# A change to a kernel

A Trainium2 kernel in Tile for eight cores. Each change is traced through the code before it is run; then its result is given, and at the end why.

## The inputs

From the reference program:

~~~python
kernel_name = 'mk_conv_seq_d2_conv_nchw128_r2_251faa'
~~~

The reference program's inputs, by name, type and shape, before any split over the cores:

~~~text
x: bfloat16 [8, 64, 64, 64]
L0_conv_k_td: bfloat16 [9, 64, 64]
L0_conv_k_dt: bfloat16 [9, 64, 64]
L0_conv_k_lr: bfloat16 [9, 64, 64]
L0_conv_k_rl: bfloat16 [9, 64, 64]
L1_conv_w_fc1: bfloat16 [16, 64]
L1_conv_ln1_w: bfloat16 [16]
L1_conv_ln1_b: bfloat16 [16]
L1_conv_w_fc2: bfloat16 [1600, 16]
L1_conv_ln2_w: bfloat16 [64]
L1_conv_ln2_b: bfloat16 [64]
L1_conv_w_expand: bfloat16 [256, 64]
L1_conv_w_shrink: bfloat16 [64, 256]
L1_conv_grn_gamma: bfloat16 [256]
L1_conv_grn_beta: bfloat16 [256]
~~~

## The kernel

This version passes the check below.

~~~python
import contextlib
from concourse import bass, mybir
from concourse.libnrt import PhysicalAddress, get_dma_mask_from_physical, logical_to_physical_core_id
from concourse.masks import make_identity
F32 = mybir.dt.float32
BF = mybir.dt.bfloat16
ALU = mybir.AluOpType
ACT = mybir.ActivationFunctionType
AX = mybir.AxisListType
CHUNKS = [(256 * j, 256) for j in range(8)]
ORDER = """
A.0.0.0 A.0.0.1 A.0.0.2 A.0.1.0 A.0.1.1 A.0.1.2 Bz.0 A.1.0.0 Bs.0 A.1.0.1 A.1.0.2 Cz.0 A.1.1.0 Cs.0 u2.0 A.1.1.1
A.1.1.2 Bz.1 A.2.0.0 A.2.0.1 A.2.0.2 ve.0 Bs.1 A.2.1.0 A.2.1.1 A.2.1.2 Cz.1 Cs.1 mx.0 pw.0 u2.1 A.3.0.0 A.3.0.1 D.0
ve.1 A.3.0.2 Bz.2 Bs.2 Cz.2 A.3.1.0 zn.0 Cs.2 A.3.1.1 u2.2 A.3.1.2 Bz.3 E.0.0 E.0.1 Bs.3 mx.1 pw.1 ve.2 D.1 A.4.0.0
Cz.3 A.4.0.1 A.4.0.2 GE.0.0 zn.1 mx.2 A.4.1.0 pw.2 GE.0.1 Cs.3 Sd.0.0.0 u2.3 A.4.1.1 A.4.1.2 E.1.0 Sp.0.1.3 ve.3 E.1.1
Bz.4 Bs.4 D.2 Sd.0.1.3 Cz.4 Sr.0.1.3 GE.1.0 Cs.4 A.5.0.0 u2.4 A.5.0.1 A.5.0.2 A.5.1.0 mx.3 A.5.1.1 A.5.1.2 GE.1.1 zn.2
ve.4 E.2.0 E.2.1 Sd.1.0.0 Bz.5 pw.3 Bs.5 D.3 Cz.5 GE.2.0 Cs.5 H.3 u2.5 mx.4 pw.4 zn.3 E.3.0 D.4 Sp.2.0.4 GE.2.1 E.3.1
H.3 ve.5 Sa.2.0.4 mx.5 GE.3.0 Sd.1.1.0 zn.4 GE.3.1 E.4.0 pw.5 Sp.3.0.5 GE.4.0 Sd.2.1.0 Sr.2.0.4 D.5 E.4.1 Sp.4.0.5
zn.5 Sd.3.1.0 E.5.0 Sr.3.0.5 GE.4.1 GE.5.0 E.5.1 H.6 GE.5.1 Sd.4.1.0 Sp.5.0.3 Sr.4.0.5 Sd.5.0.3 Sr.5.0.3 Sa.5.1.1
"""
def input_shard_spec():
    return {"x": (("core_a", "core_b", "hbm"), None, None, None)}
def route(src_rank, arm):
    base = arm.logical - arm.logical % 8
    s = logical_to_physical_core_id(base + src_rank, arm.node_id_4, trn_type="TRN2")
    d = logical_to_physical_core_id(base, arm.node_id_4, trn_type="TRN2")
    return get_dma_mask_from_physical(s, d), PhysicalAddress.from_phys(d, node_id=arm.node_id_4)
def kernel(tc, ins, outs):
    nc = tc.nc
    ins = {k: v[tuple(slice(None) for _ in v.shape)] for k, v in ins.items()}
    out = outs[0][tuple(slice(None) for _ in range(4))]
    x = ins["x"]
    xf = x.rearrange("b c h w -> (b c) (h w)")
    with tc.sbuf_pool(name="main", bufs=1) as P, contextlib.ExitStack() as scope:
        O = P.tile([128, 2048], BF, name="O")
        every = P.tile([128, 7 * 2048], BF, name="every")
        raw = P.tile([128, 4096], BF, name="raw")
        Y = P.tile([128, 64, 36], BF, name="Y")
        Z = P.tile([128, 68, 36], BF, name="Z")
        R = P.tile([128, 32, 64], BF, name="R")
        Q = P.tile([128, 2, 34, 36], BF, name="Q")
        W = {}
        kn = ["L0_conv_k_td", "L0_conv_k_dt", "L0_conv_k_lr", "L0_conv_k_rl"]
        for n in kn:
            W[n] = P.tile([128, 5, 128], BF, name="W" + n)
        def load_w(n, e0, e1):
            k = ins[n].rearrange("t i o -> i t o")
            w = W[n][:].rearrange("p d (e o) -> p (d e) o", e=2)
            e0.dma_start(out=w[0:64, 0:9, :], in_=k)
            e1.dma_start(out=w[64:128, 1:10, :], in_=k)
        def load_x(h0, h1, e0, e1):
            e0.dma_start(out=raw[64:128, h0 * 64:h1 * 64], in_=xf[:, h0 * 64:h1 * 64])
            e1.dma_start(out=raw[0:64, h0 * 64:h1 * 64 - 1], in_=xf[:, h0 * 64 + 1:h1 * 64])
        eps = P.tile([128, 1], F32, name="eps")
        warm = P.tile([128, 1], BF, name="warm")
        w0 = W[kn[0]][:].rearrange("p d (e o) -> p (d e) o", e=2)
        nc.sync.dma_start(out=w0[0:64, 0:9, :], in_=ins[kn[0]].rearrange("t i o -> i t o"))
        load_x(0, 8, nc.scalar, nc.sync)
        pre = P.tile([128, 128], BF, name="pre")
        nc.vector.memset(pre[:], 0.0)
        nc.vector.memset(eps[:], 1e-6)
        for n in kn:
            nc.vector.memset(W[n][0:64, 4, 64:128], 0.0)
            nc.vector.memset(W[n][64:128, 0, 0:64], 0.0)
        nc.vector.memset(Y[:, :, 0:2], 0.0)
        nc.vector.memset(Y[:, :, 34:36], 0.0)
        RB = P.tile([128, 4, 36], BF, name="RB")
        nc.vector.memset(RB[:], 0.0)
        load_x(8, 64, nc.sync, nc.scalar)
        nc.scalar.activation(warm[:], eps[:], ACT.Sqrt)
        nc.gpsimd.memset(Z[:, 2:66, 0:2], 0.0)
        nc.gpsimd.memset(Z[:, 2:66, 34:36], 0.0)
        nc.gpsimd.memset(Z[:, 0:2, :], 0.0)
        nc.gpsimd.memset(Z[:, 66:68, :], 0.0)
        nc.gpsimd.memset(Q[:, :, 0, :], 0.0)
        nc.gpsimd.memset(Q[:, :, 33, :], 0.0)
        fc1 = P.tile([128, 128], BF, name="fc1")
        fst = P.tile([125, 13, 16], BF, name="fst")
        ln1 = P.tile([128, 2], BF, name="ln1")
        ln2 = P.tile([128, 2], BF, name="ln2")
        wex = P.tile([128, 2, 64], BF, name="wex")
        wsh = P.tile([128, 256], BF, name="wsh")
        for t in (fc1, ln1, ln2, wsh):
            nc.gpsimd.memset(t[:], 0.0)
        grn = P.tile([128, 2, 2], BF, name="grn")
        load_w(kn[1], nc.sync, nc.sync)
        f2 = ins["L1_conv_w_fc2"]
        nc.sync.dma_start(out=fst[:, 0:12, :], in_=f2[0:1500].rearrange("(i p) r -> p i r", p=125))
        nc.sync.dma_start(out=fst[0:100, 12, :], in_=f2[1500:1600])
        nc.sync.dma_start(out=wex[:], in_=ins["L1_conv_w_expand"].rearrange("(g p) c -> p g c", p=128))
        nc.sync.dma_start(out=wsh[0:64, :], in_=ins["L1_conv_w_shrink"])
        for p in range(2):
            nc.sync.dma_start(out=fc1[0:16, 64 * p:64 * p + 64], in_=ins["L1_conv_w_fc1"])
        for i, n in enumerate(["L1_conv_ln1_w", "L1_conv_ln1_b"]):
            nc.sync.dma_start(out=ln1[0:16, i:i + 1], in_=ins[n].rearrange("(c a) -> c a", a=1))
        for i, n in enumerate(["L1_conv_ln2_w", "L1_conv_ln2_b"]):
            nc.sync.dma_start(out=ln2[0:64, i:i + 1], in_=ins[n].rearrange("(c a) -> c a", a=1))
        for i, n in enumerate(["L1_conv_grn_gamma", "L1_conv_grn_beta"]):
            nc.sync.dma_start(out=grn[:, i, :], in_=ins[n].rearrange("(g c) -> c g", g=2))
        for n in kn[2:]:
            load_w(n, nc.sync, nc.sync)
        ident = P.tile([128, 128], BF, name="ident")
        m32 = P.tile([128, 32], BF, name="m32")
        c16 = P.tile([128, 16], BF, name="c16")
        rep = P.tile([128, 128], BF, name="rep")
        selq = P.tile([128, 4], BF, name="selq")
        bmask = P.tile([128, 128], BF, name="bmask")
        b0m = P.tile([128, 128], BF, name="b0m")
        b1m = P.tile([128, 128], BF, name="b1m")
        ones = P.tile([128, 128], F32, name="ones")
        mhalf = P.tile([128, 8], F32, name="mhalf")
        phalf = P.tile([128, 2], F32, name="phalf")
        f1c = P.tile([128, 128], F32, name="f1c")
        lnr = P.tile([128, 2], F32, name="lnr")
        fcr = P.tile([125, 13, 128], BF, name="fcr")
        Tp = P.tile([128, 64, 7, 7], BF, name="Tp")
        F = P.tile([128, 2, 3, 3, 128], BF, name="F")
        ln2f = P.tile([64, 1], F32, name="ln2f")
        mh = P.tile([128, 2, 128], BF, name="mh")
        weS = P.tile([128, 256], BF, name="weS")
        weT = P.tile([128, 256], BF, name="weT")
        weZ = P.tile([128, 2, 2, 256], BF, name="weZ")
        wsT = P.tile([128, 2, 128], BF, name="wsT")
        be = P.tile([128, 2], F32, name="be")
        bs = P.tile([128, 1], F32, name="bs")
        gam = P.tile([128, 2], F32, name="gam")
        wsg = P.tile([128, 2, 64], BF, name="wsg")
        mean4 = P.tile([128, 128], BF, name="mean4")
        onesb = P.tile([128, 128], BF, name="onesb")
        half = P.tile([128, 1], F32, name="half")
        colsum = P.tile([128, 65], F32, name="colsum")
        psum01 = P.tile([128, 1], F32, name="psum01")
        make_identity(nc, ident[:])
        nc.gpsimd.tensor_add(m32[:], ident[:, 0:32], ident[:, 32:64])
        nc.gpsimd.tensor_add(m32[:], m32[:], ident[:, 64:96])
        nc.gpsimd.tensor_add(m32[:], m32[:], ident[:, 96:128])
        nc.gpsimd.memset(c16[:], 0.0)
        nc.gpsimd.tensor_scalar(c16[0:16, :], ident[0:16, 0:16], -1.0 / 16, 1.0 / 4096, ALU.add, ALU.mult)
        for t, v in ((selq, 0.0), (bmask, 0.0), (rep, 0.0), (mh, 0.0), (weS, 0.0), (weT, 0.0), (ones, 1.0 / 64), (mean4, 1.0 / 256), (onesb, 1.0 / 64), (half, 0.5e-6), (mhalf, -0.5), (phalf, 0.5), (f1c, 0.0), (fcr, 0.0), (Tp, 0.0), (F, 0.0), (weZ, 0.0)):
            nc.gpsimd.memset(t[:], v)
        for k in range(4):
            s = slice(32 * k, 32 * k + 32)
            nc.gpsimd.memset(selq[s, k:k + 1], 1.0 / 64)
            nc.gpsimd.memset(bmask[s, s], 1.0)
            nc.gpsimd.tensor_copy(rep[0:16, 32 * k:32 * k + 16], ident[0:16, 0:16])
        for h in range(2):
            nc.gpsimd.tensor_scalar(
                mh[0:64, h, :].rearrange("p (k c) -> p k c", c=32),
                ident[0:64, 32 * h:32 * h + 32].rearrange("p (k c) -> p k c", k=1).to_broadcast([64, 4, 32]), -1.0 / 64, None, ALU.add)
        def prep(PP):
            for k in range(4):
                nc.gpsimd.tensor_copy(fcr[:, 0:12, 32 * k:32 * k + 16], fst[:, 0:12, :])
                nc.gpsimd.tensor_copy(fcr[0:100, 12, 32 * k:32 * k + 16], fst[0:100, 12, :])
                yield
            t1 = PP.tile([128, 512], F32, name="t1", tag="t")
            nc.tensor.matmul(t1[:, 0:16], fc1[:], c16[:], start=True, stop=True)
            for k in range(4):
                nc.scalar.copy(f1c[:, 32 * k:32 * k + 16], t1[:, 0:16])
            yield
            t1b = PP.tile([128, 512], F32, name="t1b", tag="t")
            nc.tensor.matmul(t1b[:, 0:2], rep[:], ln1[:], start=True, stop=True)
            nc.scalar.copy(lnr[:], t1b[:, 0:2])
            yield
            nc.gpsimd.tensor_scalar(b0m[:], bmask[:], lnr[:, 0:1], None, ALU.mult)
            nc.gpsimd.tensor_scalar(b1m[:], bmask[:], lnr[:, 1:2], None, ALU.mult)
            yield
            for k in range(4):
                tt = PP.tile([128, 512], F32, name="tt", tag="t")
                blocks = range(4 * k, min(4 * k + 4, 13))
                for j in blocks:
                    rows = 125 if j < 12 else 100
                    nc.tensor.matmul(tt[:, 125 * (j - 4 * k):125 * (j - 4 * k) + rows], fcr[0:rows, j, :], ident[0:rows, 0:rows], start=True, stop=True)
                    yield
                nch = 20 if k < 3 else 4
                nc.scalar.copy(Tp[:, 20 * k:20 * k + nch, 1:6, 1:6], tt[:, 0:25 * nch].rearrange("p (c a b) -> p c a b", a=5, b=5))
                yield
            t2 = PP.tile([128, 512], F32, name="t2", tag="t")
            nc.tensor.matmul(t2[:, 0:128], wex[:].rearrange("p g c -> p (g c)"), ident[:], start=True, stop=True)
            for g in range(2):
                nc.scalar.copy(weT[0:64, 128 * g:128 * g + 128], t2[64 * g:64 * g + 64, 0:128])
            yield
            for g in range(2):
                t3 = PP.tile([128, 512], F32, name="t3", tag="t")
                nc.tensor.matmul(t3[:, 0:64], wsh[:, 128 * g:128 * g + 128], ident[:, 0:64], start=True, stop=True)
                nc.scalar.copy(wsT[:, g, 0:64], t3[:, 0:64])
                nc.scalar.copy(wsT[:, g, 64:128], t3[:, 0:64])
                yield
            nc.scalar.copy(ln2f[:], ln2[0:64, 0:1])
            nc.scalar.mul(weS[0:64, :], weT[0:64, :], ln2f[:])
            t4 = PP.tile([128, 512], F32, name="t4", tag="t")
            for g in range(2):
                nc.tensor.matmul(t4[:, g:g + 1], weT[:, 128 * g:128 * g + 128], ln2[:, 1:2], start=True, stop=True)
            nc.scalar.copy(be[:], t4[:, 0:2])
            nc.gpsimd.tensor_copy(gam[:], grn[:, 0, :])
            for g in range(2):
                nc.scalar.mul(wsg[:, g, :], wsT[:, g, 0:64], gam[:, g:g + 1])
            yield
            t5 = PP.tile([128, 512], F32, name="t5", tag="t")
            for g in range(2):
                nc.tensor.matmul(t5[:, 0:1], wsT[:, g, :], grn[:, 1, g:g + 1], start=(g == 0), stop=(g == 1))
            nc.scalar.copy(bs[:], t5[:, 0:1])
            yield
            for h in range(2):
                t6 = PP.tile([128, 512], F32, name="t6", tag="t")
                for g in range(2):
                    nc.tensor.matmul(t6[:, 128 * g:128 * g + 128], mh[:, h, :], weS[:, 128 * g:128 * g + 128], start=True, stop=True)
                    yield
                for k in range(4):
                    s = slice(32 * k, 32 * k + 32)
                    nc.scalar.copy(weZ[s, k & 1, h, :], t6[s, 0:256])
                    yield
            for k in range(4):
                ph, pw = k >> 1, k & 1
                s = slice(32 * k, 32 * k + 32)
                for dw in range(3):
                    for ow in range(2):
                        b = 2 * (dw - 1) + pw - ow + 2
                        if not 0 <= b <= 4:
                            continue
                        for h in range(2):
                            eng = nc.gpsimd.tensor_copy if h else nc.scalar.copy
                            for oh in range(2):
                                a = 2 * (0 - 1) + ph - oh + 2
                                eng(F[s, h, dw, :, 64 * oh + 32 * ow:64 * oh + 32 * ow + 32],
                                    Tp[s, 32 * h:32 * h + 32, a + 1:a + 6:2, b + 1].rearrange("p c d -> p d c"))
                        yield
        hsq = P.tile([128, 1], BF, name="hsq")
        hv = P.tile([128, 1], F32, name="hv")
        L0 = P.tile([128, 128], BF, name="L0")
        L1 = P.tile([128, 128], BF, name="L1")
        epv = P.tile([128, 1], F32, name="epv")
        wc = P.tile([128, 2, 3, 3, 128], BF, name="wc")
        G = P.tile([128, 2, 64, 64], BF, name="G")
        ss = P.tile([128, 2, 12], F32, name="ss")
        nc.gpsimd.memset(ss[:], 0.0)
        with tc.psum_pool(name="pv", bufs=1) as PV:
            hp = PV.tile([128, 16], F32, name="hp", tag="v")
            wps = PV.tile([128, 512], F32, name="wps", tag="rp")
            def junk():
                nc.tensor.matmul(wps[:], W[kn[3]][:, 2, :], Z[:, 10:26, 2:34], start=True, stop=True)
            for i in range(7):
                nc.tensor.matmul(wps[:], pre[:], pre[:].rearrange("p (a f) -> p a f", a=1).to_broadcast([128, 4, 128]), start=True, stop=True)
            with tc.psum_pool(name="pscan", bufs=4) as PS, tc.psum_pool(name="pprep", bufs=2) as PP, tc.sbuf_pool(name="kscan", bufs=2) as KS:
                def conv(ps, n, row, start, stop):
                    for i, d in enumerate(range(5)):
                        nc.tensor.matmul(ps[:], W[n][:, d, :], row[:, d:d + 32], start=(start and i == 0), stop=(stop and i == 4))
                def keep(n, r, reps=10):
                    nc.tensor.matmul(wps[:, 0:32 * reps], W[n][:, 2, :], r[:, 2:34].rearrange("p (a m) -> p a m", a=1).to_broadcast([128, reps, 32]), start=True, stop=True)
                def ahead(n, old, alone=False):
                    ps = PS.tile([128, 32], F32, name="ps")
                    conv(ps, n, old, True, alone)
                    return ps
                count = [0]
                def relu(ps, acc=None):
                    r = RB[:, count[0] % 4, :]
                    count[0] += 1
                    if acc is None:
                        nc.vector.tensor_scalar(r[:, 2:34], ps[:], 0.0, None, ALU.max)
                    else:
                        nc.vector.tensor_scalar(r[:, 2:34], ps[:], 0.0, None, ALU.max, ALU.add, accum_out=acc)
                    return r
                todo = prep(PP)
                with tc.manual_schedule(engines={mybir.EngineType.DVE}):
                    for s0, s1 in ((0, 9),):
                        nc.vector.tensor_copy(w0[64:128, s0 + 1:s1 + 1, :], w0[0:64, s0:s1, :])
                    for pw in range(2):
                        nc.vector.tensor_copy(Y[64 * (1 - pw):64 * (1 - pw) + 64, 0, 2:34], raw[64:128, pw:64:2])
                for h0, h1 in [(8 * i, 8 * i + 8) for i in range(2, 8)]:
                    nc.scalar.copy(Y[:, h0:h1, 2:34], raw[:, 64 * h0:64 * h1:2].rearrange("p (h m) -> p h m", m=32))
                for h in range(16):
                    if h:
                        nc.vector.scalar_tensor_tensor(out=Y[:, h, 2:34], in0=ps[:], scalar=0.0, in1=raw[:, 64 * h:64 * h + 64:2], op0=ALU.max, op1=ALU.add)
                    ps = ahead(kn[0], Y[:, h, :], True)
                    keep(kn[0], Y[:, h, :], 12)
                for h in range(16, 64):
                    n = kn[0] if h < 63 else kn[1]
                    r = relu(ps)
                    ps = ahead(n, Y[:, h, :])
                    conv(ps, n, r, False, True)
                    keep(n, r)
                    nc.vector.tensor_add(Y[:, h, 2:34], Y[:, h, 2:34], r[:, 2:34])
                    if h >= 36:
                        next(todo, None)
                def rephase(h, r):
                    q, m = h & 1, h >> 1
                    for pw in range(2):
                        src = slice(64 * (1 - pw), 64 * (1 - pw) + 64)
                        dst = Z[64 * (1 - q):64 * (1 - q) + 64, 2 + pw:66:2, 2 + m]
                        if r is None:
                            nc.scalar.copy(dst, Y[src, h, 2:34])
                        else:
                            nc.vector.tensor_add(dst, Y[src, h, 2:34], r[src, 2:34])
                rephase(63, None)
                for h in range(62, 0, -1):
                    r = relu(ps)
                    ps = ahead(kn[1], Y[:, h, :])
                    conv(ps, kn[1], r, False, True)
                    keep(kn[1], r)
                    rephase(h, r)
                for pw in range(2):
                    src = slice(64 * (1 - pw), 64 * (1 - pw) + 64)
                    nc.vector.scalar_tensor_tensor(out=Z[64:128, 2 + pw:66:2, 2], in0=ps[src, :], scalar=0.0, in1=Y[src, 0, 2:34], op0=ALU.max, op1=ALU.add)
                cc = scope.enter_context(tc.collective(replica_groups=[list(range(8))], shared_outs=[every[:]], sems=len(CHUNKS)))
                ps = ahead(kn[2], Z[:, 2, :], True)
                keep(kn[2], Z[:, 2, :])
                for w in range(1, 64):
                    n = kn[2] if w < 63 else kn[3]
                    r = relu(ps)
                    ps = ahead(n, Z[:, 2 + w, :])
                    conv(ps, n, r, False, True)
                    keep(n, r)
                    nc.vector.tensor_add(Z[:, 2 + w, 2:34], Z[:, 2 + w, 2:34], r[:, 2:34])
                    next(todo, None)
                for _ in todo:
                    pass
                Rv = R[:].rearrange("p (m e) w -> p e m w", e=2)
                def column(w):
                    if w >= 2:
                        j = KS.tile([128, 32], BF, name="j")
                        nc.scalar.activation(j[:], Z[:, 2 + w, 2:34], ACT.Copy, accum_out=colsum[:, w:w + 1])
                    for b in range(2):
                        for q in range(2):
                            hf = 1 - q
                            dst = Rv[64 * b:64 * b + 64, q, :, w]
                            src = Z[64 * hf:64 * hf + 64, 2 + w, 2 + 16 * b:18 + 16 * b]
                            if b == hf:
                                nc.scalar.copy(dst, src)
                            else:
                                nc.gpsimd.tensor_copy(dst, src)
                j = KS.tile([128, 32], BF, name="j")
                nc.scalar.activation(j[:], Z[:, 3, 2:34], ACT.Copy, accum_out=colsum[:, 64:65])
                column(63)
                ms = scope.enter_context(contextlib.ExitStack())
                for w in range(62, -1, -1):
                    if w == 1:
                        ms.enter_context(tc.manual_schedule(engines={mybir.EngineType.PE, mybir.EngineType.Activation, mybir.EngineType.DVE, mybir.EngineType.Pool}))
                    col = Z[:, 2 + w, 2:34]
                    if w:
                        r = relu(ps, colsum[:, 1:2] if w == 1 else None)
                        ps = ahead(kn[3], Z[:, 2 + w, :])
                        conv(ps, kn[3], r, False, True)
                        keep(kn[3], r)
                        if w == 1:
                            nc.vector.tensor_reduce(out=psum01[:], in_=colsum[:, 1:65], axis=AX.X, op=ALU.add)
                        nc.vector.tensor_add(col, col, r[:, 2:34])
                    else:
                        nc.vector.scalar_tensor_tensor(out=col, in0=ps[:], scalar=0.0, in1=col, op0=ALU.max, op1=ALU.add, accum_out=colsum[:, 0:1])
                    if w >= 1:
                        column(w)
                    if w % 16 == 0:
                        for kb in range(4):
                            ph, pw = kb >> 1, kb & 1
                            for h in range(2):
                                s0 = 64 * (1 - ph) + 32 * h
                                nc.sync.dma_start(out=Q[32 * kb:32 * kb + 32, h, 1 + w // 2:9 + w // 2, :], in_=Z[s0:s0 + 32, 2 + w + pw:18 + w:2, :])
            for i, c in enumerate((psum01[:], colsum[:, 0:1])):
                nc.tensor.matmul(hp[:, 0:1], f1c[:], c, start=(i == 0), stop=(i == 1))
            with tc.psum_pool(name="pz", bufs=2) as PZ, tc.psum_pool(name="pe", bufs=2) as PE_, tc.sbuf_pool(name="wk", bufs=4) as K:
                vp = PZ.tile([128, 2, 256], F32, name="z")
                junk()
                nc.scalar.activation(hsq[:], hp[:, 0:1], ACT.Square)
                nc.vector.tensor_scalar(L0[:], b0m[:], hp[:, 0:1], None, ALU.mult)
                nc.tensor.matmul(vp[:, 0, 0:1], onesb[:], hsq[:], start=True, stop=True)
                junk()
                nc.scalar.activation(hv[:], vp[:, 0, 0:1], ACT.Sqrt, bias=eps[:])
                nc.scalar.activation(warm[:], be[:, 0:1], ACT.Gelu)
                nc.vector.scalar_tensor_tensor(out=L1[:], in0=b1m[:], scalar=hv[:], in1=L0[:], op0=ALU.mult, op1=ALU.add)
                parts = [(24, 8), (16, 8), (12, 4), (8, 4), (4, 4), (0, 4)]
                T = [{} for _ in parts]
                def A(k, h, dw):
                    q, nw = parts[k]
                    n = 32 * nw
                    t = T[k]
                    if (h, dw) == (0, 0):
                        t["z"] = PZ.tile([128, 2, 256], F32, name="z")
                    for dh in range(3):
                        nc.tensor.matmul(t["z"][:, h, 0:n].rearrange("p (w m) -> p w m", m=32), wc[:, h, dw, dh, :],
                                         Q[:, h, q + dw:q + dw + nw, 1 + dh:33 + dh], start=(dw == 0 and dh == 0), stop=(dw == 2 and dh == 2))
                def Bz(k):
                    n = 32 * parts[k][1]
                    t = T[k]
                    t["zc"] = K.tile([128, 2, 256], BF, name="zc")
                    nc.scalar.copy(t["zc"][:, :, 0:n], t["z"][:, :, 0:n])
                def Bs(k):
                    n = 32 * parts[k][1]
                    t = T[k]
                    t["sq"] = K.tile([128, 2, 256], BF, name="sq")
                    zc = t["zc"][:, :, 0:n]
                    nc.vector.tensor_mul(t["sq"][:, :, 0:n], zc, zc)
                def stat(k, i, d):
                    v = T[k]["v"]
                    for b in range(parts[k][1] // 4):
                        for h in range(2):
                            nc.tensor.matmul(v[:, i, 4 * b:4 * b + 4], d[:, h, 128 * b:128 * b + 128], selq[:], start=(h == 0), stop=(h == 1))
                def Cz(k):
                    T[k]["v"] = PV.tile([128, 2, 8], F32, name="v", tag="v")
                    stat(k, 1, T[k]["zc"])
                def Cs(k):
                    stat(k, 0, T[k]["sq"])
                def u2(k):
                    t = T[k]
                    t["u2"] = K.tile([128, 8], F32, name="u2")
                    m = parts[k][1]
                    nc.scalar.activation(t["u2"][:, 0:m], t["v"][:, 1, 0:m], ACT.Square)
                def ve(k):
                    t = T[k]
                    t["ve"] = K.tile([128, 8], F32, name="ve")
                    m = parts[k][1]
                    nc.vector.scalar_tensor_tensor(out=t["ve"][:, 0:m], in0=t["v"][:, 0, 0:m], scalar=1.0, in1=t["u2"][:, 0:m], op0=ALU.mult, op1=ALU.subtract)
                def mx(k):
                    t = T[k]
                    m = parts[k][1]
                    nc.gpsimd.tensor_scalar(t["ve"][:, 0:m], t["ve"][:, 0:m], 0.0, epv[:], ALU.max, ALU.add)
                def pw(k):
                    t = T[k]
                    m = parts[k][1]
                    t["rs"] = K.tile([128, 8], BF, name="rs")
                    nc.gpsimd.tensor_tensor(t["rs"][:, 0:m], t["ve"][:, 0:m], mhalf[:, 0:m], ALU.pow)
                def D(k):
                    t = T[k]
                    n = 32 * parts[k][1]
                    rs = t["rs"]
                    rp = PV.tile([128, 256], F32, name="rp", tag="rp")
                    for b in range(n // 128):
                        for j in range(4):
                            nc.tensor.matmul(rp[32 * j:32 * j + 32, 128 * b:128 * b + 128], rs[:, 4 * b + j:4 * b + j + 1].to_broadcast([128, 32]), ident[:], start=True, stop=True)
                    t["rp"] = rp
                def zn(k):
                    t = T[k]
                    n = 32 * parts[k][1]
                    rp = t["rp"]
                    t["zn"] = K.tile([128, 2, 256], BF, name="zn")
                    nc.vector.tensor_mul(t["zn"][:, :, 0:n], rp[:, 0:n].rearrange("p (h f) -> p h f", h=1).to_broadcast([128, 2, n]), t["zc"][:, :, 0:n])
                def E(k, g):
                    t = T[k]
                    nw = parts[k][1]
                    n = 32 * nw
                    t[g] = PE_.tile([128, 2, 512], F32, name="e", tag="e")
                    ev = t[g][:, :, 0:2 * n].rearrange("p h (m w e) -> p h e w m", e=2, w=nw)
                    for pw in range(2):
                        for h in range(2):
                            for ph in range(2):
                                s = slice(64 * ph, 64 * ph + 64)
                                nc.tensor.matmul(ev[:, ph, pw], weZ[s, pw, h, 128 * g:128 * g + 128], t["zn"][s, h, 0:n], start=(h == 0), stop=(h == 1))
                def ws(k):
                    q, nw = parts[k]
                    return slice(2 * q, 2 * q + 2 * nw)
                def GE(k, g):
                    nw = parts[k][1]
                    gv = G[:, g, :, ws(k)].rearrange("p (m e) w -> p e m w", e=2)
                    nc.scalar.activation(gv, T[k][g][:, :, 0:64 * nw].rearrange("p e (m w) -> p e m w", w=2 * nw), ACT.Gelu, bias=be[:, g:g + 1])
                def sums(k, g, m):
                    n = 2 * parts[k][1]
                    first = {0: "d", 1: "a", 2: "d", 3: "d", 4: "a", 5: "p"}[m]
                    if m in (0, 1, 5):
                        todo = [(first, slice(0, 64), k)]
                    else:
                        todo = [(first, slice(0, 32), k), ({2: "a", 3: "p", 4: "p"}[m], slice(32, 64), 6 + k)]
                    return n, {e: (hs, ss[:, g, j:j + 1]) for e, hs, j in todo}
                def Sd(k, g, m):
                    n, w = sums(k, g, m)
                    hs, acc = w["d"]
                    gw = G[:, g, hs, ws(k)]
                    jk = K.tile([128, 64, 16], BF, name="jkd")
                    nc.vector.tensor_tensor_reduce(out=jk[:, hs, 0:n], in0=gw, in1=gw, scale=1.0, scalar=0.0, op0=ALU.mult, op1=ALU.add, accum_out=acc)
                def Sa(k, g, m):
                    n, w = sums(k, g, m)
                    hs, acc = w["a"]
                    jk = K.tile([128, 64, 16], BF, name="jka")
                    nc.scalar.activation(jk[:, hs, 0:n], G[:, g, hs, ws(k)], ACT.Square, accum_out=acc)
                def Sp(k, g, m):
                    n, w = sums(k, g, m)
                    hs, acc = w["p"]
                    c = hs.stop - hs.start
                    T[k]["p", g] = K.tile([128, 1024], BF, name="jkp")
                    gw = G[:, g, hs, ws(k)]
                    nc.gpsimd.tensor_mul(T[k]["p", g][:, 0:c * n].rearrange("p (h w) -> p h w", w=n), gw, gw)
                def Sr(k, g, m):
                    n, w = sums(k, g, m)
                    hs, acc = w["p"]
                    c = (hs.stop - hs.start) * n
                    jk = K.tile([128, 1024], BF, name="jkr")
                    nc.vector.tensor_scalar(jk[:, 0:c], T[k]["p", g][:, 0:c], 1.0, None, ALU.mult, ALU.add, accum_out=acc)
                def H(k):
                    if "h" not in T[0]:
                        T[0]["h"] = PZ.tile([128, 2, 256], F32, name="z")
                    for i in range(k):
                        nc.tensor.matmul(T[0]["h"][:, 0, :], W[kn[3]][:, 2, :], Z[:, 2:10, 2:34], start=True, stop=True)
                kc = K.tile([128, 6, 384], BF, name="kc")
                kps = [None] * 6
                def kp(i):
                    if i in (0, 1, 3):
                        t = PE_.tile([128, 2, 512], F32, name="kp", tag="e")[:, 0, :]
                    elif i == 2:
                        t = PZ.tile([128, 2, 256], F32, name="z")[:].rearrange("p a b -> p (a b)")
                    else:
                        t = PV.tile([128, 512], F32, name="kps", tag=("rp", "v")[i - 4])[:]
                    kps[i] = t[:, 0:384]
                    nc.tensor.matmul(kps[i], L1[:], F[:, i // 3, i % 3].rearrange("p a b -> p (a b)"), start=True, stop=True)
                def mask(i, eng, src):
                    eng.tensor_mul(wc[:, i // 3, i % 3].rearrange("p a (k c) -> p (a k) c", c=32),
                                   src.rearrange("p (k c) -> p k c", c=32),
                                   m32[:].rearrange("p (k c) -> p k c", k=1).to_broadcast([128, 12, 32]))
                def direct(i):
                    mask(i, nc.vector, kps[i])
                def staged(i, eng):
                    nc.scalar.copy(kc[:, i, :], kps[i])
                    mask(i, eng, kc[:, i, :])
                kp(0)
                direct(0)
                kp(1)
                direct(1)
                kp(2)
                kp(4)
                kp(5)
                staged(2, nc.vector)
                staged(4, nc.gpsimd)
                kp(3)
                direct(3)
                staged(5, nc.vector)
                nc.vector.tensor_scalar(epv[:], hv[:], hv[:], 1e-6, ALU.mult, ALU.mult)
                column(0)
                run = {f.__name__: f for f in (A, Bz, Bs, Cz, Cs, u2, ve, mx, pw, D, zn, E, GE, Sd, Sa, Sp, Sr, H)}
                for step_ in ORDER.split():
                    f, *args = step_.split(".")
                    run[f](*map(int, args))
                s2 = P.tile([128, 2], F32, name="s2")
                gx = P.tile([128, 2], BF, name="gx")
                rn = P.tile([128, 1], F32, name="rn")
                wg = P.tile([128, 2, 64], F32, name="wg")
                wf = P.tile([128, 2, 64], BF, name="wf")
                mp = PV.tile([128, 1], F32, name="mp", tag="v")
                nc.tensor.matmul(mp[:], ones[:], half[:], start=True, stop=False)
                mpool = PV.tile([128, 512], F32, name="mpool", tag="rp")
                nc.vector.tensor_reduce(out=s2[:], in_=ss[:], axis=AX.X, op=ALU.add)
                nc.gpsimd.tensor_tensor(gx[:], s2[:], phalf[:, 0:2], ALU.pow)
                def grn_tail():
                    for g in range(2):
                        nc.tensor.matmul(mp[:], mean4[:], gx[:, g:g + 1], start=False, stop=(g == 1))
                    nc.vector.tensor_mul(wg[:], wsg[:], gx[:].rearrange("p (g a) -> p g a", a=1).to_broadcast([128, 2, 64]))
                    nc.vector.reciprocal(rn[:], mp[:])
                    nc.vector.scalar_tensor_tensor(out=wf[:], in0=wg[:], scalar=rn[:], in1=wsT[:, :, 0:64], op0=ALU.mult, op1=ALU.add)
            Gf = G[:].rearrange("p g h w -> p g (h w)")
            Rf = R[:].rearrange("p h w -> p (h w)")
            subs = [(0, 128), (128, 128), (256, 256), (512, 512), (1024, 512), (1536, 512)]
            with tc.psum_pool(name="po", bufs=6) as PO:
                o = []
                for s0, n in subs:
                    o.append(PO.tile([128, 512], F32, name="o"))
                    nc.tensor.matmul(o[-1][:, 0:n], ident[:], Rf[:, s0:s0 + n], start=True, stop=False)
                def warmup(reps):
                    for i in range(reps):
                        nc.tensor.matmul(mpool[:, 0:256], W[kn[3]][:, 2, :], Z[:, 2:10, 2:34], start=True, stop=True)
                warmup(2)
                grn_tail()
                warmup(6)
                for i, (s0, n) in enumerate(subs):
                    for g in range(2):
                        for b in range(2):
                            f0 = 2048 * b + s0
                            nc.tensor.matmul(o[i][64 * b:64 * b + 64, 0:n], wf[:, g, :], Gf[:, g, f0:f0 + n], start=False, stop=(g == 1))
                    for c in range(0, n, 256):
                        m = min(n, 256)
                        if i % 2:
                            nc.scalar.activation(O[:, s0 + c:s0 + c + m], o[i][:, c:c + m], ACT.Identity, bias=bs[:])
                        else:
                            nc.vector.tensor_scalar(O[:, s0 + c:s0 + c + m], o[i][:, c:c + m], bs[:], None, ALU.add)
        ms.close()
        ms.enter_context(tc.manual_schedule(engines={mybir.EngineType.SP, mybir.EngineType.Activation, mybir.EngineType.Pool}))
        of = out.rearrange("r c h w -> r c (h w)")
        for arm in tc.SwitchCoreId([mybir.EngineType.Pool, mybir.EngineType.SP]):
            rank = arm.logical % 8
            if rank:
                mask, pa = route(rank, arm)
                for j, (s0, n) in enumerate(CHUNKS):
                    e0 = 7 * s0 + (rank - 1) * n
                    cc.remote_dma(every[:, e0:e0 + n], O[:, s0:s0 + n], remote_sem=cc.sems[j], pid=pa.pnc, routing_id=pa.rid, dma_engine_mask=mask)
            else:
                cc.wait_entry_barrier(synchronizes=[])
                inc = sum(bin(route(r, arm)[0]).count("1") for r in range(1, 8))
                for j, (s0, n) in enumerate(CHUNKS):
                    cc.wait_inc(cc.sems[j], inc, acquire=[every[:, 7 * s0:7 * (s0 + n)]])
                ob = of.rearrange("r c (b f) -> r b c f", b=2)
                def others(j):
                    s0, n = CHUNKS[j]
                    for b in range(2):
                        nc.sync.dma_start(
                            out=ob[1:8, b, :, s0:s0 + n].rearrange("r c f -> c r f"),
                            in_=every[64 * b:64 * b + 64, 7 * s0:7 * (s0 + n)].rearrange("p (r f) -> p r f", r=7))
                def own(f0, f1):
                    nc.sync.dma_start(out=ob[0, :, :, f0:f1], in_=O[:, f0:f1])
                own(0, 512)
                own(512, 1280)
                others(0)
                own(1280, 2048)
                for j in range(1, 8):
                    others(j)
~~~

## The check

Each version is built for the chip and then run in the instruction-level simulator with its race detector on. The run must end, and the outputs must be finite and agree with the reference within bounds. A version can fail by a data race, a semaphore race, a deadlock, NaN or inf, wrong values, a read of memory that it has not written, or a refusal by the build. The simulator fills memory that was never written with NaN and refuses most reads of bytes that still belong to an earlier tile. Tile gives a tile its slot at its first write; tiles of one tag take their slots in the order in which the code first writes them, while other ready work may be reordered; a deadlock over slots is found when the kernel is built.

## Change 1, to the kernel above

~~~diff
--- before.py
+++ after.py
@@ -111,6 +111,10 @@
         mhalf = P.tile([128, 8], F32, name="mhalf")
         phalf = P.tile([128, 2], F32, name="phalf")
         f1c = P.tile([128, 128], F32, name="f1c")
+        f1h = P.tile([128, 128], BF, name="f1h")
+        f1l = P.tile([128, 128], BF, name="f1l")
+        csb = P.tile([128, 3], BF, name="csb")
+        psh = P.tile([128, 2], BF, name="psh")
         lnr = P.tile([128, 2], F32, name="lnr")
         fcr = P.tile([125, 13, 128], BF, name="fcr")
         Tp = P.tile([128, 64, 7, 7], BF, name="Tp")
@@ -136,7 +140,7 @@
         nc.gpsimd.tensor_add(m32[:], m32[:], ident[:, 96:128])
         nc.gpsimd.memset(c16[:], 0.0)
         nc.gpsimd.tensor_scalar(c16[0:16, :], ident[0:16, 0:16], -1.0 / 16, 1.0 / 4096, ALU.add, ALU.mult)
-        for t, v in ((selq, 0.0), (bmask, 0.0), (rep, 0.0), (mh, 0.0), (weS, 0.0), (weT, 0.0), (ones, 1.0 / 64), (mean4, 1.0 / 256), (onesb, 1.0 / 64), (half, 0.5e-6), (mhalf, -0.5), (phalf, 0.5), (f1c, 0.0), (fcr, 0.0), (Tp, 0.0), (F, 0.0), (weZ, 0.0)):
+        for t, v in ((selq, 0.0), (bmask, 0.0), (rep, 0.0), (mh, 0.0), (weS, 0.0), (weT, 0.0), (ones, 1.0 / 64), (mean4, 1.0 / 256), (onesb, 1.0 / 64), (half, 0.5e-6), (mhalf, -0.5), (phalf, 0.5), (f1c, 0.0), (f1h, 0.0), (fcr, 0.0), (Tp, 0.0), (F, 0.0), (weZ, 0.0)):
             nc.gpsimd.memset(t[:], v)
         for k in range(4):
             s = slice(32 * k, 32 * k + 32)
@@ -156,6 +160,9 @@
             nc.tensor.matmul(t1[:, 0:16], fc1[:], c16[:], start=True, stop=True)
             for k in range(4):
                 nc.scalar.copy(f1c[:, 32 * k:32 * k + 16], t1[:, 0:16])
+                nc.scalar.copy(f1h[:, 32 * k:32 * k + 16], t1[:, 0:16])
+            yield
+            nc.gpsimd.tensor_sub(f1l[:], f1c[:], f1h[:])
             yield
             t1b = PP.tile([128, 512], F32, name="t1b", tag="t")
             nc.tensor.matmul(t1b[:, 0:2], rep[:], ln1[:], start=True, stop=True)
@@ -317,7 +324,7 @@
                 def column(w):
                     if w >= 2:
                         j = KS.tile([128, 32], BF, name="j")
-                        nc.scalar.activation(j[:], Z[:, 2 + w, 2:34], ACT.Copy, accum_out=colsum[:, w:w + 1])
+                        nc.scalar.activation(j[:], Z[:, 2 + w, 2:34], ACT.Copy, accum_out=colsum[:, w:w + 1] if w > 2 else csb[:, 2:3])
                     for b in range(2):
                         for q in range(2):
                             hf = 1 - q
@@ -332,19 +339,23 @@
                 column(63)
                 ms = scope.enter_context(contextlib.ExitStack())
                 for w in range(62, -1, -1):
-                    if w == 1:
+                    if w == 2:
                         ms.enter_context(tc.manual_schedule(engines={mybir.EngineType.PE, mybir.EngineType.Activation, mybir.EngineType.DVE, mybir.EngineType.Pool}))
                     col = Z[:, 2 + w, 2:34]
                     if w:
-                        r = relu(ps, colsum[:, 1:2] if w == 1 else None)
+                        r = relu(ps, csb[:, 1:2] if w == 1 else None)
                         ps = ahead(kn[3], Z[:, 2 + w, :])
                         conv(ps, kn[3], r, False, True)
                         keep(kn[3], r)
+                        if w == 2:
+                            nc.vector.tensor_reduce(out=psum01[:], in_=colsum[:, 3:65], axis=AX.X, op=ALU.add)
                         if w == 1:
-                            nc.vector.tensor_reduce(out=psum01[:], in_=colsum[:, 1:65], axis=AX.X, op=ALU.add)
+                            nc.vector.tensor_sub(psh[:, 1:2], psum01[:], psh[:, 0:1])
                         nc.vector.tensor_add(col, col, r[:, 2:34])
+                        if w == 2:
+                            nc.vector.tensor_copy(psh[:, 0:1], psum01[:])
                     else:
-                        nc.vector.scalar_tensor_tensor(out=col, in0=ps[:], scalar=0.0, in1=col, op0=ALU.max, op1=ALU.add, accum_out=colsum[:, 0:1])
+                        nc.vector.scalar_tensor_tensor(out=col, in0=ps[:], scalar=0.0, in1=col, op0=ALU.max, op1=ALU.add, accum_out=csb[:, 0:1])
                     if w >= 1:
                         column(w)
                     if w % 16 == 0:
@@ -353,8 +364,9 @@
                             for h in range(2):
                                 s0 = 64 * (1 - ph) + 32 * h
                                 nc.sync.dma_start(out=Q[32 * kb:32 * kb + 32, h, 1 + w // 2:9 + w // 2, :], in_=Z[s0:s0 + 32, 2 + w + pw:18 + w:2, :])
-            for i, c in enumerate((psum01[:], colsum[:, 0:1])):
-                nc.tensor.matmul(hp[:, 0:1], f1c[:], c, start=(i == 0), stop=(i == 1))
+            hparts = [(f1h, psh[:, 0:1]), (f1l, psh[:, 0:1]), (f1h, psh[:, 1:2])] + [(f1h, csb[:, w:w + 1]) for w in (2, 1, 0)]
+            for i, (f, c) in enumerate(hparts):
+                nc.tensor.matmul(hp[:, 0:1], f[:], c, start=(i == 0), stop=(i == 5))
             with tc.psum_pool(name="pz", bufs=2) as PZ, tc.psum_pool(name="pe", bufs=2) as PE_, tc.sbuf_pool(name="wk", bufs=4) as K:
                 vp = PZ.tile([128, 2, 256], F32, name="z")
                 junk()
~~~

### Trace

1. The hunks, in order.
 - New tiles in `P`: `f1h` and `f1l` [128,128] BF, `csb` [128,3] BF, `psh` [128,2] BF.
 - `f1h` joins the zero memset list.
 - `prep` adds four ACT copies `t1[:, 0:16]` to `f1h`, one yield, and one Pool `tensor_sub` to `f1l`.
 - `column` sends the w=2 accumulator to `csb[:, 2:3]`.
 - The scan enters `manual_schedule` at w=2 instead of w=1. The w=1 relu accumulator goes to `csb[:, 1:2]`. The reduce moves to w=2 over `colsum[:, 3:65]`. Two DVE instructions form `psh`. The w=0 accumulator goes to `csb[:, 0:1]`.
 - The `hp` group becomes six BF matmuls in place of two F32 ones. No semaphore and no pool tag is touched.

2. Space. The growth is 256+256+6+4 bytes plus padding. The large tiles of `P` (`every` 28672, `G` 16384, `raw` 8192, `Tp` 6272 and the rest) come to about 110 KB per partition. Pool `wk` holds four each of `zc`, `sq`, `zn`, `jkd`, `jka`, `jkp`, `jkr`, `kc`, about 63 KB. That is far below about 208 KiB.

3. Is all of `f1h` written before the matmul reads 128 columns? The copies write columns 32k to 32k+15 for k=0..3. Columns 32k+16 to 32k+31 come from `(f1h, 0.0)` in the memset list. `f1c` has the same two writers. `nc.gpsimd.tensor_sub(f1l[:], f1c[:], f1h[:])` writes all 128 columns, with zero minus zero in the gaps. No NaN bytes remain.

4. Do the extra yields in `prep` leave work undone? The generator is stepped from h=36 on and in the w loop, then drained by `for _ in todo: pass`. Two more steps only shift which iteration emits them. `t1` has its last reader, a copy, before the new yield, and tag "t" has two slots, so `t1b` and `tt` rotate as before. `t1` is read by ACT only; the Pool subtraction takes SBUF tiles only, which respects the ban on GpSimd touching PSUM.

5. Which sums reach `hp`? By hand:
 - w=63..3: `column(w)` writes `colsum[:, w]`, columns 3..63.
 - `colsum[:, 64]` holds the sum of the old column `Z[:, 3]`, that is w=1 before its add.
 - w=2: `csb[:, 2]`, because `w > 2` is false and w >= 2 holds, after `tensor_add` has updated the column.
 - w=1: `csb[:, 1]` is the sum of r; with `colsum[:, 64]` it gives the final column.
 - w=0: `csb[:, 0]` is the sum of the final column.
 The reduce over 3:65 is 62 columns, all written. Nothing is counted twice: `colsum[:, 0:3]` is neither written nor read now. `column(0)`, called later, is below 2 and makes no accumulator.

6. Is the reduce ordered after `column(3)`? It sits in iteration w=2, after iteration 3 emitted the ACT activation into `colsum[:, 3:4]`. Tile adds the RAW wait. That activation waits for the DVE `tensor_add` of w=3, which precedes the reduce on DVE, so no cycle appears.

7. DVE order under the manual schedule. At w=2: relu, reduce into `psum01`, add, `tensor_copy(psh[:, 0:1], psum01)`. At w=1: relu with `csb[:, 1:2]`, `tensor_sub(psh[:, 1:2], psum01, psh[:, 0:1])`, add. Then the w=0 operation. So `psh[:, 0]` is written before it is read. The Vector skill page warns that the per-operation DRAIN does not make a same-engine read after write safe; here the dependency is visible in the access patterns, and Tile generates those waits itself. There is no `tile_critical` around them.

8. Can fixing the order one iteration earlier deadlock? At w=2 PE runs five matmuls of `ahead`, five of `conv`, then `keep`. `ahead` takes a `ps` slot out of four; older ones are freed by earlier relus. The w=2 relu reads the old `ps`, which precedes these matmuls. ACT runs `column(2)`: one activation into `j` (two slots, no later reader) and two copies; Pool runs two copies. All wait only on DVE adds emitted earlier. Then w=1 relu waits on PE's w=2 conv, again earlier. All arrows point backwards in program order, so no cycle forms.

9. The PSUM group. `hp` is tag "v" and `wps` tag "rp", separate banks. The six matmuls write `hp[:, 0:1]` with start at i=0 and stop at i=5, consecutive in code. `keep` and `junk` write `wps`, so no other start clears the bits of this bank. `hparts` has 3+3=6 entries, matching `i == 5`. Both operands of each matmul are BF, shapes [128,128] and [128,1].

10. Do the ACT write of `csb[:, 2:3]` and the DVE writes of columns 0 and 1 clash? They are different bytes, 4..5 against 0..3, at 2-byte alignment. PE reads each after its writer through Tile's dependency.

11. Precision. `psh0` plus `psh1` carries the large sum to about 16 bits, and `f1h` plus `f1l` carries the weight likewise; the dropped `f1l`·`psh1` is near 2^-18. The three `csb` columns are rounded to BF and use `f1h` only, errors near 2^-9 on 3/64 of the sum, roughly 1e-4. `hp` is then used in BF tiles `hsq` and `L0`, which round more coarsely. Even if the centring in `f1c` cancels several-fold, this is small.

12. Are BF accumulator outputs legal? `accum_out=csb[...]` appears on an ACT activation, a DVE `tensor_scalar` and a `scalar_tensor_tensor`; previously every `accum_out` was F32. ScalarE sums fp32 results in its accumulator, and an accumulator read on the Vector engine is known to reject int32; the Trainium skill does not say that a BF destination is refused. A builder check on low-precision accumulation is possible. The `tensor_reduce`, the plainest reduction, still writes F32 `psum01`. The question stays open, since the printed lines do not show such a check.

13. Mixed inputs: Pool subtracts BF from F32, and DVE does too. DVE already multiplies F32 `rp` with BF `zc`, and the Pool path computes in fp32. All operands start at partition 0, so no two inputs start in different quadrants.

14. Weighing. Initialisation, coverage of the sums, order, the PSUM group and precision all close. The remaining risk is a build refusal over BF `accum_out`. The riskiest access otherwise is `psh[:, 0:1]` at w=1, closed by the `tensor_copy` at w=2 on the same ordered engine. The forecast is a pass, with refusal by the build as the main alternative.

Verdict before the run: it passes the check (chance of passing: 73 in 100).

### Result

The version was refused by the build.

~~~text
ValueError: Not accumulating in float32! This might be a precision bug. Fix or silence `with nc.allow_low_precision(reason=...):`
~~~

## Trying a fix

Step 12 raised this refusal and left it open: "Not accumulating in float32!" fits a BF `accum_out=csb[...]` destination, of which there are three, w=2, 1 and 0; the cut message names no line. The patch gives each an F32 accumulator, for which `colsum` columns 0 to 2 lie unused, then a rounding copy into `csb`.

~~~diff
--- before.py
+++ after.py
@@ -325,5 +325,5 @@
                     if w >= 2:
                         j = KS.tile([128, 32], BF, name="j")
-                        nc.scalar.activation(j[:], Z[:, 2 + w, 2:34], ACT.Copy, accum_out=colsum[:, w:w + 1] if w > 2 else csb[:, 2:3])
+                        nc.scalar.activation(j[:], Z[:, 2 + w, 2:34], ACT.Copy, accum_out=colsum[:, w:w + 1])
                     for b in range(2):
                         for q in range(2):
@@ -344,5 +344,5 @@
                     col = Z[:, 2 + w, 2:34]
                     if w:
-                        r = relu(ps, csb[:, 1:2] if w == 1 else None)
+                        r = relu(ps, colsum[:, 1:2] if w == 1 else None)
                         ps = ahead(kn[3], Z[:, 2 + w, :])
                         conv(ps, kn[3], r, False, True)
@@ -356,7 +356,9 @@
                             nc.vector.tensor_copy(psh[:, 0:1], psum01[:])
                     else:
-                        nc.vector.scalar_tensor_tensor(out=col, in0=ps[:], scalar=0.0, in1=col, op0=ALU.max, op1=ALU.add, accum_out=csb[:, 0:1])
+                        nc.vector.scalar_tensor_tensor(out=col, in0=ps[:], scalar=0.0, in1=col, op0=ALU.max, op1=ALU.add, accum_out=colsum[:, 0:1])
                     if w >= 1:
                         column(w)
+                    if w <= 2:
+                        (nc.scalar.copy if w else nc.vector.tensor_copy)(csb[:, w:w + 1], colsum[:, w:w + 1])
                     if w % 16 == 0:
                         for kb in range(4):
~~~

Every `accum_out` in the scan is F32 again, and the six matmuls still take BF operands. The reduce reads `colsum[:, 3:65]`, so columns 0 to 2 are not counted twice. The three copies follow their writers in program order and wait only backwards, so no cycle forms; no tile is added. What remains is a second build refusal hidden by the first, or the BF rounding of `hp`'s inputs, which step 11 found small. Chance of passing: 88 in 100.

The patched version passed the check.

The run confirms that F32 accumulators followed by rounding copies cure the fault for the check; the patched version was not run on a chip. The split BF matmuls stay. What it gives up is the direct write into `csb`: three copies are added, and the one at w=0 stands between the last sum and the last matmul of `hp`. No run tested the three redirected outputs one by one.

## Why change 1 failed

The message says what it asks: the accumulation that it refuses must have a float32 output or stand inside `nc.allow_low_precision(...)`. In the kernel before the change, these three instructions wrote `colsum`, which is F32, and the `ss` accumulators are F32 too, so the check had nothing to object to. The moved `tensor_reduce` still writes F32 `psum01` and is not to blame.

The first of the three that the builder met is likely the activation of `column(2)`, if the check covers that form; otherwise it is one of the two Vector instructions after it, at w=1 or w=0.

On a chip. The build refuses this version, so no program exists and nothing reaches a chip.

The trace in hindsight. Step 12 reached the deciding place and called a builder check on low-precision accumulation possible. It then left the question open because "the printed lines do not show such a check". Step 14 turned that open question into a pass.

What was assumed is that silence about the check favours the build accepting BF. The text headed "The check" counts a refusal by the build among the failures, and no `allow_low_precision` stands anywhere in the printed kernel. The declaration of `csb` as BF, where `colsum` and `ss` are F32, showed a dtype new to `accum_out`.

Step 12 also leaned on what it took the Trainium skill to leave unrefused, but this rule belongs to the builder, so that argument settled nothing. Step 4 miscounts: it speaks of two more steps of the generator, but the diff adds one `yield`, as step 1 says. Its conclusion stands, since the generator is drained either way. The deciding parts of steps 5 and 9 hold on recount: the patched version keeps the reduce over `colsum[:, 3:65]` and the group of six matmuls, and passes.

To carry over. When a change gives the `accum_out` of an activation a destination that is not F32, such as a BF tile, look for an enclosing `allow_low_precision`; without one, forecast a refusal by the build even where the arithmetic is sound.
